# A change to a kernel

A Trainium2 kernel in raw Bass for eight cores. Each change is traced through the code before it is run; then its result is given, and at the end why.

## The inputs

From the reference program:

~~~python
kernel_name = 'mk_macaron_d1_jaxref_1024_a3c2a1'
def setup_inputs(seed: int = 0):
    np.random.seed(seed)
    _w = jnp.asarray
    def _L0_attn_setup():
        import jax, jax.numpy as jnp
        import numpy as np
        import math
        N_HEADS, D_HEAD, D_MODEL = (16, 64, 1024)
        B, S = (4, 2048)
        NEG_MASK = -100000.0
        key = jax.random.key(seed)
        ks = jax.random.split(key, 9)
        bound = math.sqrt(6.0 / (D_MODEL + D_HEAD))
        def w(k):
            return jax.random.uniform(k, (N_HEADS, D_MODEL, D_HEAD), jnp.float32, -bound, bound)
        return {'x': jax.random.normal(ks[0], (B, S, D_MODEL), jnp.float32), 'Q_w': w(ks[1]), 'Q_b': jnp.zeros((N_HEADS, D_HEAD), jnp.float32), 'K_w': w(ks[2]), 'K_b': jnp.zeros((N_HEADS, D_HEAD), jnp.float32), 'V_w': w(ks[3]), 'V_b': jnp.zeros((N_HEADS, D_HEAD), jnp.float32), 'O_w': jax.random.uniform(ks[4], (N_HEADS, D_HEAD, D_MODEL), jnp.float32, -bound, bound), 'O_b': jnp.zeros((D_MODEL,), jnp.float32)}
    _L0_attn_in = _L0_attn_setup()
    def _L0_ffn_setup():
        import jax, jax.numpy as jnp
        import numpy as np
        D_MODEL, D_FF, RANK = (1024, 4096, 256)
        B, S = (4, 4096)
        key = jax.random.key(seed)
        ks = jax.random.split(key, 7)
        return {'x': jax.random.normal(ks[0], (B, S, D_MODEL), dtype=jnp.float32), 'U1': jax.random.normal(ks[1], (D_MODEL, RANK), dtype=jnp.float32) * 0.02, 'V1': jax.random.normal(ks[2], (RANK, D_FF), dtype=jnp.float32) * 0.02, 'b1': jnp.zeros((D_FF,), dtype=jnp.float32), 'U2': jax.random.normal(ks[3], (D_FF, RANK), dtype=jnp.float32) * 0.02, 'V2': jax.random.normal(ks[4], (RANK, D_MODEL), dtype=jnp.float32) * 0.02, 'b2': jnp.zeros((D_MODEL,), dtype=jnp.float32)}
    _L0_ffn_in = _L0_ffn_setup()
    _d = {
        "L0_attn_x": _L0_attn_in["x"],
        "L0_attn_Q_w": _L0_attn_in["Q_w"],
        "L0_attn_Q_b": _L0_attn_in["Q_b"],
        "L0_attn_K_w": _L0_attn_in["K_w"],
        "L0_attn_K_b": _L0_attn_in["K_b"],
        "L0_attn_V_w": _L0_attn_in["V_w"],
        "L0_attn_V_b": _L0_attn_in["V_b"],
        "L0_attn_O_w": _L0_attn_in["O_w"],
        "L0_attn_O_b": _L0_attn_in["O_b"],
        "L0_ffn_U1": _L0_ffn_in["U1"],
        "L0_ffn_V1": _L0_ffn_in["V1"],
        "L0_ffn_b1": _L0_ffn_in["b1"],
        "L0_ffn_U2": _L0_ffn_in["U2"],
        "L0_ffn_V2": _L0_ffn_in["V2"],
        "L0_ffn_b2": _L0_ffn_in["b2"],
    }
    _x0 = _d["L0_attn_x"]
    _d["L0_attn_x"] = jax.random.normal(jax.random.fold_in(jax.random.key(seed), 1), (8, 2048, 1024), dtype=_x0.dtype)
    del _x0
    return _d
~~~

## The kernel

This version passes the check below. Parts that the changes do not touch are left out, as marked.

~~~python
import numpy as np
import ml_dtypes
import concourse.bass as bass
import concourse.mybir as mybir
from concourse.bass_utils import run_bass_kernel_spmd
F32 = mybir.dt.float32
BF16 = mybir.dt.bfloat16
AF = mybir.ActivationFunctionType
OP = mybir.AluOpType
AX = mybir.AxisListType
S = 2048
D = 1024
NM = D // 128
NP = 8
RK = 256
DF = 4096
NF = DF // 128
TC = 512
NCH = S // TC
EPS = 1e-5
KB = 1024
C_B1, C_B2, C_QB, C_KB, C_OB, NCOL = 0, 32, 40, 48, 56, 64
class Queue:
# ... lines 24 to 29 left out
    def need(self, *tokens):
        for t in tokens:
            if t is None:
                continue
            if isinstance(t, list):
                self.need(*t)
                continue
            sem, val = t
            if self.passed.get(id(sem), 0) >= val:
                continue
            self.passed[id(sem)] = val
            self.items.append(lambda e, sem=sem, val=val: e.wait_ge(sem, val))
    def do(self, fn):
        self.n += 1
        self.items.append(lambda e, fn=fn: fn(e).then_inc(self.sem, 1))
        return (self.sem, self.n)
    def run(self, fn):
        self.items.append(fn)
# ... lines 48 to 52 left out
class Landing:
# ... lines 54 to 56 left out
    def load(self, q, out, src):
        self.n += 16
        q.items.append(lambda e, out=out, src=src: e.dma_start(out, src).then_inc(self.sem, 16))
        return (self.sem, self.n)
def build_nc(debug=()):
# ... lines 62 to 74 left out
    d_vb = dram("vb", [1, D])
# ... lines 76 to 82 left out
    dbg = {n: dram("dbg_" + n, [NCH, 128, NM, TC], kind="ExternalOutput") for n in debug}
    PE, ACT, DVE, POOL, SP = (Queue(nc, n) for n in ("pe", "act", "dve", "pool", "sp"))
# ... lines 85 to 90 left out
    def at(name, shape, dt, off):
        return nc.alloc_sbuf_tensor_at(name, [128] + shape, dt, offset=off)
    R_X, R_YB, R_AT = region(64 * KB), region(32 * KB), region(32 * KB)
    R_V, R_QK, R_PT, R_W = region(24 * KB), region(24 * KB), region(8 * KB), region(16 * KB)
    R_SQ, R_RS, R_VAR = region(8 * KB), region(4 * KB), region(4 * KB)
    R_C = region(5 * KB)
    x = at("x", [NCH, NM, TC], F32, R_X)
    yb = at("yb", [NCH, NM, TC], BF16, R_YB)
    attn = at("attn", [NCH, NP, TC], BF16, R_AT)
    sq = at("sq", [NM, TC], BF16, R_SQ)
    rstd = at("rstd", [2, TC], F32, R_RS)
    var = at("var", [2, TC], F32, R_VAR)
    cbf = at("cb", [4, 128], BF16, R_C)
# ... lines 104 to 110 stand in the diff
    epsc = small[:, 0:1]
    b2h = small[:, 1:9]
    nmax = small[:, 9:17]
    ucol = small[:, 17:21]
    nbias = small[:, 21:25]
    ps = nc.alloc_psum_tensor("ps", [128, 8, 512], F32)
    bank_free = {b: None for b in range(8)}
    ld_cb, ld_cf, ld_cols, ld_vb = (Landing(nc, n) for n in ("cb", "cf", "cols", "vb"))
    t_cb = ld_cb.load(SP, cbf[:, :, :], d_cb)
    ld_x = [[Landing(nc, f"x{c}{i}") for i in range(4)] for c in range(NCH)]
    t_x = [[None] * 4 for _ in range(NCH)]
    def load_x(c, i):
        t_x[c][i] = ld_x[c][i].load(SP, x[:, c, 2 * i:2 * i + 2, :], d_x[c, :, 2 * i:2 * i + 2, :])
    t_eps = POOL.do(lambda e: e.memset(epsc, EPS))
    def ln_cast(c, i, xb, x_ready, free=None):
        DVE.need(x_ready, free)
        return DVE.do(lambda e: e.tensor_copy(xb[:, 2 * i:2 * i + 2, :], x[:, c, 2 * i:2 * i + 2, :]))
    def ln_square(i, xb, ready, free, on_act=False):
        o, a = sq[:, 2 * i:2 * i + 2, :], xb[:, 2 * i:2 * i + 2, :]
        if on_act:
            ACT.need(ready, free)
            return ACT.do(lambda e: e.activation(o, a, AF.Square))
        POOL.need(ready, free)
        return POOL.do(lambda e: e.tensor_tensor(o, a, a, OP.mult))
    def ln_sum(b, tiles, ready):
        PE.need(bank_free[b])
        t = None
        for m in range(NM):
            PE.need(ready[m // 2])
            f = lambda e, m=m: e.matmul(ps[:, b, :], ones, tiles[:, m, :], start=(m == 0), stop=(m == NM - 1))
            if m < NM - 1:
                PE.run(f)
            else:
# ... lines 144 to 184 stand in the diff
        PE.need(F["t_pb"][c], F["t_v1"][fc // 4], F["t_gelu"].get(g - 3), bank_free[b])
        bank_free[b] = None
        PE.run(lambda e: e.matmul(ps[:, b, :], F["v1"][:, fc // 4, 0, 128 * (fc % 4):128 * (fc % 4 + 1)],
                                  F["pb"][:, c % 2, 0, :], start=True, stop=False))
        t = PE.do(lambda e: e.matmul(ps[:, b, :], F["v1"][:, fc // 4, 1, 128 * (fc % 4):128 * (fc % 4 + 1)],
                                     F["pb"][:, c % 2, 1, :], start=False, stop=True))
        if fc == NF - 1:
            F["pb_free"][c % 2] = t
        ACT.need(t, F["t_u2"].get(g - 4), t_cols)
        F["t_gelu"][g] = ACT.do(lambda e: e.activation(
            F["hb"][:, g % 4, :], ps[:, b, :], AF.Gelu_apprx_tanh, bias=cols[:, C_B1 + fc:C_B1 + fc + 1]))
    def ffn_u2(F, g):
        c, fc = divmod(g, NF)
        PE.need(F["t_gelu"][g], F["t_u2w"][fc // 4])
        t = None
        for m in range(2):
            if fc == 0:
                PE.need(bank_free[3 + m])
            f = lambda e, m=m: e.matmul(ps[:, 3 + m, :], F["u2"][:, fc, 128 * m:128 * (m + 1)],
                                        F["hb"][:, g % 4, :], start=(fc == 0), stop=(fc == NF - 1))
            if m == 0:
                PE.run(f)
# ... lines 207 to 209 left out
        if fc == NF - 1:
# ... lines 211 to 213 left out
            t1 = ACT.do(lambda e: e.activation(F["qm"][:, c % 2, 1, :], ps[:, 4, :], AF.Copy, scale=0.5))
# ... lines 215 to 227 left out
        bank_free[b] = t
        return t
    def new_ffn(**kw):
        F = dict(t_pb={}, t_gelu={}, t_u2={}, t_qm={}, pb_free=[None, None], qm_free=[None, None],
                 rstd0_free=None)
# ... lines 233 to 241 left out
    pb = at("pb", [2, 2, TC], BF16, R_QK + 4 * KB)
# ... lines 243 to 260 left out
    t1 = ln_sum(5, xb0, cast0)
    t2 = ln_sum(6, sq, sq0)
# ... lines 263 to 266 left out
        u1_cast.append(POOL.do(lambda e, i=i: e.tensor_copy(
            u1b[:, 4 * i:4 * i + 4, :].rearrange("p c r -> p (c r)"), stg[:, u1_st[i][0], :])))
# ... lines 269 to 286 left out
    bank_free[7] = t
    tk = u1_chunk(F1, 0, (5, 6), xb0, cast0)
# ... lines 289 to 310 left out
    t_yb = [None] * NCH
    L = {}
# ... lines 313 to 341 left out
    def f1_break(c):
# ... lines 343 to 347 left out
        if c + 1 < NCH:
            tk = u1_chunk(F1, c + 1, (6, 7), yb[:, c + 1], None)
# ... lines 350 to 353 left out
    def put(c, s, fn, *args):
        extra.setdefault(NF * c + s, []).append(lambda: fn(*args))
    for c in range(NCH):
# ... lines 357 to 373 left out
        if c + 1 < NCH:
            put(c, 2, f1_stat, c + 1, 5, 6)
        for m in range(8):
            put(c, 4 + (3 * m) // 2, ln2_tile, c - 1, m, vb[m % 3])
        put(c, 18, ln2_stat, c - 1, 7, 5)
        put(c, 21, f1_break, c)
        for m in range(8):
            put(c, 22 + m, ln2_scale, c - 1, m)
    for c in range(1, NCH - 1):
        for i in range(4):
            put(c - 1, 29 + i // 2, ln1_prep, c + 1, i)
        put(c - 1, 31, ln1_squares, c + 1)
    ld_sc = [Landing(nc, f"sc{i}") for i in range(4)]
    t_sc = []
    def keep_weights():
        SP.need(F1["t_v1"], F1["t_u2w"], F1["t_u1"], F1["t_v2"])
        t_sc.extend([ld_sc[0].load(SP, s_v1, v1b[:, :, :, :]), ld_sc[1].load(SP, s_u2, u2b[:, :, :]),
                     ld_sc[2].load(SP, s_u1, u1b[:, :, :]), ld_sc[3].load(SP, s_v2, v2b[:, :, :])])
    put(1, 4, keep_weights)
    V = [at(f"V{i}", [16, 2, 192], BF16, R_V + 12 * KB * i) for i in range(2)]
    QZ = [at(f"QZ{i}", [2, S], BF16, R_QK + 12 * KB * i) for i in range(2)]
    KM = [at(f"KM{i}", [S], BF16, R_QK + 12 * KB * i + 8 * KB) for i in range(2)]
    pt = at("pt", [4, 2, TC], BF16, R_PT)
    wqk = at("wqk", [2, NM, 128], BF16, R_W)
    wvb = at("wvb", [NM, 256], BF16, R_W + 4 * KB)
# ... lines 399 to 405 stand in the diff
    wq_free = [None, None]
    wv_free = [None]
    vslot_free = [None, None]
    t_V = {}
    t_QK = {}
    qk_free = [None, None]
    t_nb = {}
# ... lines 413 to 446 stand in the diff
            f = lambda e, k=k: e.matmul(ps[:, b, :], wqk[:, which, k, :], yb[:, ch, k, :],
                                        start=(k == 0), stop=(k == NM - 1))
            if k < NM - 1:
                PE.run(f)
                yield 1
            else:
                t = PE.do(f)
        if ch == NCH - 1:
            wq_free[which] = t
        n = nsq_n[0] % 4
        nsq_n[0] += 1
        nsq = nsq_b if p == 0 else nsq_a
        csl = slice(TC * ch, TC * (ch + 1))
        DVE.need(t, qk_free[s], t_cols)
        toks = []
        if which == 0:
            for h in range(2):
                r = slice(64 * h, 64 * h + 64)
                toks.append(DVE.do(lambda e, r=r, h=h: e.tensor_scalar(
                    QZ[s][r, h, csl], ps[r, b, :], cols[r, C_QB + p:C_QB + p + 1], None, OP.add)))
        else:
            toks.append(DVE.do(lambda e: e.tensor_scalar(
                KM[s][:, csl], ps[:, b, :], cols[:, C_KB + p:C_KB + p + 1], None, OP.add)))
        bank_free[b] = toks[-1]
        t_QK.setdefault(p, []).extend(toks)
        POOL.need(toks, nsq_free[n])
        if which == 0:
            for h in range(2):
                r = slice(64 * h, 64 * h + 64)
                POOL.need(POOL.drained())
                tn = POOL.do(lambda e, r=r, h=h: e.tensor_tensor(
                    nsq[r, n, :], QZ[s][r, h, csl], QZ[s][r, h, csl], OP.mult))
            POOL.need(tn)
        else:
            tn = POOL.do(lambda e: e.tensor_tensor(nsq[:, n, :], KM[s][:, csl], KM[s][:, csl], OP.mult))
        L["n", p, which, ch] = (n, tn)
        yield 1
# ... lines 484 to 490 stand in the diff
        DVE.need(t)
        j = 4 * which + ch
        t = DVE.do(lambda e: e.tensor_reduce(nmax[:, j:j + 1], ps[:, b, :], AX.X, OP.max))
        bank_free[b] = t
        L["m", p] = t
        yield 1
    def bound(p):
        DVE.need(L["m", p])
        t = DVE.do(lambda e: e.tensor_reduce(ucol[:, 0:2], nmax.rearrange("p (a b) -> p a b", a=2), AX.X, OP.max))
        DVE.need(t)
        t = DVE.do(lambda e: e.scalar_tensor_tensor(ucol[:, 2:3], ucol[:, 0:1], 1e-12, ucol[:, 1:2],
                                                    OP.max, OP.mult))
        DVE.need(t)
        t = DVE.do(lambda e: e.tensor_scalar(ucol[:, 2:3], ucol[:, 2:3], 1e-30, None, OP.max))
        ACT.need(t)
        t = ACT.do(lambda e: e.activation(ucol[:, 3:4], ucol[:, 2:3], AF.Ln))
# ... lines 507 to 513 stand in the diff
            if h == 0:
                PE.run(f)
            else:
                t = PE.do(f)
        DVE.need(t, L.get(("qkend", p - 2)))
        t = DVE.do(lambda e: e.tensor_copy(nbias[:, 2 * (p % 2):2 * (p % 2) + 2], ps[:, b, 0:2]))
# ... lines 520 to 547 stand in the diff
            pass
    def wqk_load(p, which):
# ... lines 550 to 571 stand in the diff
        POOL.need(st_free)
        t_one.append(POOL.do(lambda e: e.memset(V[i][:, :, :, 64:128], 1.0)))
    def q_zeros(i):
        for h in range(2):
            r = slice(64 - 64 * h, 128 - 64 * h)
            POOL.need(POOL.drained())
            t_z.append(POOL.do(lambda e, h=h, r=r: e.memset(QZ[i][r, h, :], 0.0)))
        POOL.need(POOL.drained())
    for w in range(2):
# ... lines 581 to 589 stand in the diff
        if g < NCH * NF:
            if g == 0:
                for fn in extra.pop(0, []):
                    fn()
            ffn_v1(F1, g)
        for fn in extra.pop(g, []):
            fn()
        if g >= 2:
            ffn_u2(F1, g - 2)
    assert not extra, extra.keys()
    vslot_free = [t_one, t_one]
    qk_free[1] = t_z[:2]
    POOL.need(F1["t_u2"][127], F1["t_gelu"][127])
    q_zeros(0)
    for m in range(NM):
        if m % 2 == 0:
            for w in range(2):
# ... lines 607 to 646 stand in the diff
    ORDER = [(0, 0), (1, 0), (0, 1), (1, 1), (2, 0), (2, 1), (3, 0), (3, 1)]
    ORDER7 = [(0, 0), (0, 1), (1, 0), (1, 1), (2, 0), (2, 1), (3, 0), (3, 1)]
    steps = []
    for p in range(NP):
        for it, (c, h) in enumerate(ORDER7 if p == NP - 1 else ORDER):
            n = 2 * c + 2
# ... lines 653 to 659 stand in the diff
        return max(0, 128 * (kt - 4 * c))
    def qk_step(i):
        p, c, h, r, n, it = steps[i]
        s = (p + 1) % 2
        lo = 256 if r == n - 1 else 0
        sl = i % 2
        PE.need(t_e.get(i - 2), t_QK[p])
        if i < 2:
            PE.need(bank_free[2 * sl], bank_free[2 * sl + 1])
        t = None
        for j in range(2):
            kt = 2 * r + j
            f = lambda e, j=j, kt=kt: e.matmul(
                ps[:, 2 * sl + j, lo:TC], KM[s][:, 128 * kt:128 * (kt + 1)],
                QZ[s][:, h, TC * c + lo:TC * (c + 1)], start=True, stop=True)
            if j == 0:
                PE.run(f)
# ... lines 677 to 679 left out
        ACT.need(t, t_av.get(i - 4), t_nb[p])
        if i < 4:
            ACT.need(t_sc)
# ... lines 683 to 691 left out
        if r == n - 1 and (i + 1 == len(steps) or steps[i + 1][0] != p):
            L["qkend", p] = t_e[i]
            qk_free[s] = t
    def av_step(i):
        p, c, h, r, n, it = steps[i]
        gr, pr = p // 2, p % 2
        b = 4 + it % 2
        if r == 0:
            PE.need(bank_free[b])
        PE.need(L["pt", i], [t_V[gr, 2 * r + j] for j in range(2)], t_one)
        t = None
        for j in range(2):
            kt = 2 * r + j
            lo = tile_cols(c, kt)
            f = lambda e, kt=kt, lo=lo, j=j: e.matmul(
                ps[:, b, lo:TC], V[gr % 2][:, kt, pr, 64 * h:64 * h + 128], pt[:, i % 4, j, lo:TC],
                start=(kt == 0), stop=(kt == 4 * c + 3), skip_group_check=True)
            if j == 0:
                PE.run(f)
            else:
                t = PE.do(f)
        t_av[i] = t
        if r < n - 1:
            return
# ... lines 716 to 782 stand in the diff
    u1c = at("u1c", [NM, RK], BF16, R_QK + 20 * KB)
    pb2 = at("pb2", [2, 2, TC], BF16, R_V + 8 * KB)
    v1c = at("v1c", [8, 2, 512], BF16, R_YB)
    u2c = at("u2c", [NF, RK], BF16, R_YB + 16 * KB)
    v2c = at("v2c", [2, D], BF16, R_V + 12 * KB)
    qm2 = at("qm2", [2, 2, TC], BF16, R_V + 16 * KB)
    hb2 = at("hb2", [4, TC], BF16, R_PT)
    ld_wo = [Landing(nc, f"wo{i}") for i in range(3)]
    F2 = new_ffn(u1=u1c, v1=v1c, u2=u2c, v2=v2c, hb=hb2, pb=pb2, qm=qm2)
    t_wo = [None] * NM
    t_x2 = [[None] * NM for _ in range(NCH)]
    wos_free = [None] * 3
    def wo_load(m):
        SP.need(wos_free[m % 3], vslot_free[0])
        L["wo", m] = ld_wo[m % 3].load(SP, wos[:, m % 3], d_wo[m])
    def wo_cast(m, q):
# ... lines 799 to 805 stand in the diff
            PE.need([t_at[k, c, h] for h in range(2)])
            f = lambda e, k=k: e.matmul(ps[:, b, :], wo[:, m, k, :], attn[:, c, k, :],
                                        start=(k == 0), stop=(k == NP - 1))
            if k < NP - 1:
                PE.run(f)
                yield 1
            else:
                t = PE.do(f)
        L["oend"] = t
        DVE.need(t, t_cols)
        t = DVE.do(lambda e: e.scalar_tensor_tensor(
            x[:, c, m, :], ps[:, b, :], cols[:, C_OB + m:C_OB + m + 1], x[:, c, m, :], OP.add, OP.add))
# ... lines 818 to 834 stand in the diff
            wo_load(m + 3)
    def ffn2_weights():
        SP.need(L["ybend"], t_sc)
        F2["t_v1"] = [ld_sc[0].load(SP, v1c[:, :, :, :], s_v1)] * 8
        F2["t_u2w"] = [ld_sc[1].load(SP, u2c[:, :, :], s_u2)] * 8
        SP.need(L["qk6"])
        F2["t_u1"] = ld_sc[2].load(SP, u1c[:, :, :], s_u1)
# ... lines 842 to 932 stand in the diff
    F2["t_v2"] = ld_sc[3].load(SP, v2c[:, :, :], s_v2)
    F2["qm_free"] = [[t_av[len(steps) - 1]], [t_av[len(steps) - 1]]]
    for b in range(4):
        bank_free[b] = t_e[len(steps) - 1 - (1 if (len(steps) - 1) % 2 != b // 2 else 0)]
    for g in range(-4, 0):
        F2["t_u2"][g] = t_av[len(steps) - 1]
# ... lines 939 to 945 stand in the diff
        SP.need(t)
        ld_out.load(SP, d_out[c, :, m, :], x[:, c, m, :])
    def f2_stat(c, b1, b2):
        a = ln_sum(b1, xb3[c % 2], L["c3", c])
        b = ln_sum(b2, sq, L["s3", c])
        L["sq3f"] = b
        L["v3", c] = ln_var(0, b1, a, b2, b, F2["rstd0_free"])
    def f2_break(c):
        t = ln_rstd(0, 1, L["v3", c + 1])
# ... lines 955 to 969 stand in the diff
        if g < NCH * NF:
            ffn_v1(F2, g)
        for fn in extra.pop(g, []):
            fn()
        if g >= 2:
            ffn_u2(F2, g - 2)
    assert not extra
    for m in range(NM):
        out_tile(3, m, (5, 6, 7)[m % 3])
    SP.need((ld_out.sem, ld_out.n))
    with nc.Block() as blk:
        blk.sync(SP.play)
# ... lines 982 to 984 left out
        blk.gpsimd(POOL.play)
    return nc
def host_inputs(inputs):
    f = lambda n: np.asarray(inputs["L0_" + n])
    x = f("attn_x")
    def proj(w):
        w = w.transpose(1, 0, 2).reshape(NM, 128, NP, 128)
# ... lines 992 to 1006 left out
    common = dict(
        u1=c(f("ffn_U1").reshape(2, 4, 128, RK).transpose(0, 2, 1, 3)),
# ... lines 1009 to 1024 left out
~~~

## The check

Each version is built for the chip and then run in the instruction-level simulator with its race detector on. The run must end, and the outputs must be finite and agree with the reference within bounds. A version can fail by a data race, a semaphore race, a deadlock, NaN or inf, wrong values, a read of memory that it has not written, or a refusal by the build. The simulator fills memory that was never written with NaN and refuses most reads of bytes that still belong to an earlier tile. The race detector takes semaphore waits and drains, with what follows from them, as order. Queue order serves between TensorE's matmuls and transposes, except in the row-tile case below; on another engine it does not order a compute instruction's write after an earlier compute instruction's read, whatever the distance. It also counts as data races, when nothing orders them, two engines on one PSUM bank and 32-partition quadrant, reads included; two matmuls from different row tiles of one tiling mode into one bank and quadrant; and two Pool instructions in which different Q7 cores both read or both write the same 16 partitions, the cores being counted from each operand's start partition. A wait on an engine's compute instruction covers its earlier compute instructions. Most reads of SBUF or PSUM bytes last written under another tensor's name are refused, padding included.

## Change 1, to the kernel above

~~~diff
--- before.py
+++ after.py
@@ -104,7 +104,7 @@
     sel = at("cfs", [2, 128], F32, R_C + KB)
     cols = at("cols", [NCOL], F32, R_C + 2 * KB)
     small = at("small", [32], F32, R_C + 2 * KB + 256)
-    vbr = at("vbr", [256], F32, R_C + 3 * KB)
+    vbr = at("vbr", [512], F32, R_C + 3 * KB)
     ones = cbf[:, 0, :]
     blk2 = cbf[:, 1, :]
     mask = cbf[:, 2:4, :]
@@ -144,41 +144,42 @@
                 t = PE.do(f)
         return t
     def ln_var(slot, b1, t1, b2, t2, free):
+        return ln_var2(slot, b2, t2, ln_var1(slot, b1, t1, free))
+    def ln_var1(slot, b1, t1, free):
         ACT.need(t1, free)
-        ta = ACT.do(lambda e: e.activation(rstd[:, slot, :], ps[:, b1, :], AF.Square))
-        bank_free[b1] = ta
-        DVE.need(ta, t2)
-        td = DVE.do(lambda e: e.tensor_tensor(var[:, slot, :], ps[:, b2, :], rstd[:, slot, :], OP.subtract))
-        bank_free[b2] = td
-        return td
+        bank_free[b1] = ACT.do(lambda e: e.activation(rstd[:, slot, :], ps[:, b1, :], AF.Square))
+        return bank_free[b1]
+    def ln_var2(slot, b2, t2, t_sq):
+        DVE.need(t_sq, t2)
+        bank_free[b2] = DVE.do(lambda e: e.tensor_tensor(var[:, slot, :], ps[:, b2, :], rstd[:, slot, :], OP.subtract))
+        return bank_free[b2]
     def ln_rstd(lo, hi, ready):
         ACT.need(ready, t_eps)
         t = ACT.do(lambda e: e.activation(var[:, lo:hi, :], var[:, lo:hi, :], AF.Ln, bias=epsc))
         ACT.need(t)
         return ACT.do(lambda e: e.activation(rstd[:, lo:hi, :], var[:, lo:hi, :], AF.Exp, scale=-0.5))
+    def u1_half(F, c, m, b, xb, ready):
+        PE.need(bank_free[b], ready, F["t_u1"])
+        t = None
+        for k in range(NM):
+            f = lambda e, k=k: e.matmul(ps[:, b, :], F["u1"][:, k, 128 * m:128 * (m + 1)], xb[:, k, :],
+                                        start=(k == 0), stop=(k == NM - 1))
+            if k < NM - 1:
+                PE.run(f)
+            else:
+                t = PE.do(f)
+        return t
+    def u1_evict_half(F, c, m, b, tok, t_rstd):
+        DVE.need(tok, t_rstd, F["pb_free"][c % 2])
+        t = DVE.do(lambda e: e.tensor_tensor(F["pb"][:, c % 2, m, :], ps[:, b, :], rstd[:, 0, :], OP.mult))
+        bank_free[b] = t
+        F["t_pb"].setdefault(c, []).append(t)
+        F["rstd0_free"] = t
     def u1_chunk(F, c, banks, xb, ready):
-        toks = []
+        return [u1_half(F, c, m, banks[m], xb, ready) for m in range(2)]
+    def u1_evict(F, c, banks, toks, t_rstd):
         for m in range(2):
-            b = banks[m]
-            PE.need(bank_free[b], ready, F["t_u1"])
-            for k in range(NM):
-                f = lambda e, b=b, k=k, m=m: e.matmul(
-                    ps[:, b, :], F["u1"][:, k, 128 * m:128 * (m + 1)], xb[:, k, :],
-                    start=(k == 0), stop=(k == NM - 1))
-                if k < NM - 1:
-                    PE.run(f)
-                else:
-                    toks.append(PE.do(f))
-        return toks
-    def u1_evict(F, c, banks, toks, t_rstd):
-        out = []
-        for m in range(2):
-            DVE.need(toks[m], t_rstd, F["pb_free"][c % 2])
-            out.append(DVE.do(lambda e, m=m: e.tensor_tensor(
-                F["pb"][:, c % 2, m, :], ps[:, banks[m], :], rstd[:, 0, :], OP.mult)))
-            bank_free[banks[m]] = out[-1]
-        F["t_pb"][c] = out
-        F["rstd0_free"] = out[-1]
+            u1_evict_half(F, c, m, banks[m], toks[m], t_rstd)
     def ffn_v1(F, g):
         c, fc = divmod(g, NF)
         b = g % 3
@@ -399,7 +400,7 @@
     wst = at("wst", [2, NM, 128], F32, R_W + 8 * KB)
     nsq_a = at("nsq_a", [4, TC], BF16, R_SQ)
     nsq_b = at("nsq_b", [4, TC], BF16, R_PT)
-    LR = at("LR", [2, TC], F32, R_SQ + 4 * KB)
+    LR = [at("LR0", [TC], F32, R_RS + 2 * KB), at("LR1", [TC], F32, R_VAR + 2 * KB)]
     ld_w = [Landing(nc, f"w{i}") for i in range(2)]
     w_stage_free = [None, None]
     t_w = {}
@@ -413,34 +414,40 @@
     nsq_free = [t_sc] * 4
     nsq_n = [0]
     ab_n = [0]
-    def aux_bank():
+    def main_bank():
         ab_n[0] += 1
         return 6 + ab_n[0] % 2
+    def side_bank():
+        return 6 + (ab_n[0] + 1) % 2
     def w_load(i, src, free=None):
         SP.need(w_stage_free[i], free)
         return ld_w[i].load(SP, wst[:, i], src)
     def w_cast(i, t_ld, dst, free):
         POOL.need(t_ld, free)
         return POOL.do(lambda e: e.tensor_copy(dst, wst[:, i]))
-    def w_center(i, t_cast, dst):
-        b = aux_bank()
-        PE.need(t_cast, bank_free[b])
-        t = None
-        for k in range(NM):
-            f = lambda e, k=k: e.matmul(ps[:, b, 0:128], ones, dst[:, k, :], start=(k == 0), stop=(k == NM - 1))
-            if k < NM - 1:
-                PE.run(f)
-            else:
-                t = PE.do(f)
+    def w_center(pieces):
+        b = side_bank()
+        out = []
+        for n, (i, t_cast, dst) in enumerate(pieces):
+            PE.need(t_cast, bank_free[b])
+            for k in range(NM):
+                f = lambda e, k=k, n=n, dst=dst: e.matmul(ps[:, b, 128 * n:128 * n + 128], ones, dst[:, k, :],
+                                                          start=(k == 0), stop=(k == NM - 1))
+                if k < NM - 1:
+                    PE.run(f)
+                else:
+                    t = PE.do(f)
         DVE.need(t)
-        t = DVE.do(lambda e: e.tensor_tensor(dst, wst[:, i], ps[:, b:b + 1, 0:128].broadcast_to([128, NM, 128]),
-                                             OP.subtract))
+        for n, (i, t_cast, dst) in enumerate(pieces):
+            t = DVE.do(lambda e, n=n, i=i, dst=dst: e.tensor_tensor(
+                dst, wst[:, i], ps[:, b:b + 1, 128 * n:128 * n + 128].broadcast_to([128, NM, 128]), OP.subtract))
+            w_stage_free[i] = t
+            out.append(t)
         bank_free[b] = t
-        w_stage_free[i] = t
-        return t
+        return out
     def qk_proj(p, which, ch):
         s = (p + 1) % 2
-        b = aux_bank()
+        b = main_bank()
         PE.need(t_w["qk"[which], p], t_yb[ch], bank_free[b])
         t = None
         for k in range(NM):
@@ -484,7 +491,7 @@
     def norm(p, which, ch):
         n, tn = L["n", p, which, ch]
         nsq = nsq_b if p == 0 else nsq_a
-        b = aux_bank()
+        b = side_bank()
         PE.need(tn, bank_free[b])
         t = PE.do(lambda e: e.matmul(ps[:, b, :], blk2, nsq[:, n, :], start=True, stop=True))
         nsq_free[n] = t
@@ -507,7 +514,7 @@
         ACT.need(t)
         L["u", p] = ACT.do(lambda e: e.activation(ucol[:, 3:4], ucol[:, 3:4], AF.Exp, scale=0.5))
     def bound_out(p):
-        b = aux_bank()
+        b = side_bank()
         PE.need(L["u", p], bank_free[b], t_cf)
         for h in range(2):
             f = lambda e, h=h: e.matmul(ps[:, b, h:h + 1], sel[:, h, :], ucol[:, 3:4], start=True, stop=True)
@@ -520,28 +527,32 @@
         bank_free[b] = t
         t_nb[p] = t
         yield 1
-    def v_proj(gr, kt):
-        b = aux_bank()
-        PE.need(t_w["v", gr], t_yb[kt // 4], bank_free[b])
-        t = None
-        for k in range(NM):
-            f = lambda e, k=k: e.matmul(ps[:, b, 0:256], yb[:, kt // 4, k, 128 * (kt % 4):128 * (kt % 4 + 1)],
-                                        wvb[:, k, :], start=(k == 0), stop=(k == NM - 1))
-            if k < NM - 1:
-                PE.run(f)
-                if k % 2:
-                    yield 1
-            else:
-                t = PE.do(f)
-        if kt == 15:
+    def v_proj(gr, kt0):
+        b = main_bank()
+        PE.need(t_w["v", gr], t_yb[kt0 // 4], bank_free[b])
+        for kt in (kt0, kt0 + 1):
+            o = 256 * (kt - kt0)
+            for k in range(NM):
+                f = lambda e, k=k, kt=kt, o=o: e.matmul(
+                    ps[:, b, o:o + 256], yb[:, kt // 4, k, 128 * (kt % 4):128 * (kt % 4 + 1)],
+                    wvb[:, k, :], start=(k == 0), stop=(k == NM - 1))
+                if k < NM - 1:
+                    PE.run(f)
+                    if k % 2:
+                        yield 1
+                else:
+                    t = PE.do(f)
+                    if kt == kt0:
+                        yield 1
+        DVE.need(t, vslot_free[gr % 2], t_vb[0])
+        dst = V[gr % 2][:, kt0:kt0 + 2, :, :].rearrange("p t a (h d) -> p (t a) h d", h=3)[:, :, 0:3:2, :]
+        td = DVE.do(lambda e: e.tensor_tensor(
+            dst, ps[:, b, :].rearrange("p (a h d) -> p a h d", a=4, h=2),
+            vbr[:, :].rearrange("p (a h d) -> p a h d", a=4, h=2), OP.add))
+        t_V[gr, kt0] = t_V[gr, kt0 + 1] = td
+        bank_free[b] = td
+        if kt0 == 14:
             wv_free[0] = t
-        DVE.need(t, vslot_free[gr % 2], t_vb[0])
-        dst = V[gr % 2][:, kt, :, :].rearrange("p a (h d) -> p a h d", h=3)[:, :, 0:3:2, :]
-        t = DVE.do(lambda e: e.tensor_tensor(
-            dst, ps[:, b, 0:256].rearrange("p (a h d) -> p a h d", a=2, h=2),
-            vbr[:, :].rearrange("p (a h d) -> p a h d", a=2, h=2), OP.add))
-        bank_free[b] = t
-        t_V[gr, kt] = t
         yield 1
     def go(gen):
         for _ in gen:
@@ -550,22 +561,23 @@
         L["wl", p, which] = w_load(which, (d_wq if which == 0 else d_wk)[p])
     def wqk_cast(p, which):
         L["wc", p, which] = w_cast(which, L["wl", p, which], wqk[:, which], wq_free[which])
-    def wqk_center(p, which):
-        t_w["qk"[which], p] = w_center(which, L["wc", p, which], wqk[:, which])
+    def wqk_center(p):
+        t_w["q", p], t_w["k", p] = w_center([(w, L["wc", p, w], wqk[:, w]) for w in range(2)])
         yield 1
         yield 1
     def wv_load(gr, j):
         L["vl", gr, j] = w_load(j, d_wv[2 * gr + j])
     def wv_cast(gr, j):
         L["vc", gr, j] = w_cast(j, L["vl", gr, j], wvb[:, :, 128 * j:128 * (j + 1)], wv_free[0])
-    def wv_center(gr, j):
-        t_w.setdefault(("v", gr), []).append(w_center(j, L["vc", gr, j], wvb[:, :, 128 * j:128 * (j + 1)]))
+    def wv_center(gr):
+        t_w["v", gr] = w_center([(j, L["vc", gr, j], wvb[:, :, 128 * j:128 * (j + 1)]) for j in range(2)])
         yield 1
         yield 1
     t_vb = [None]
     def vb_load(gr):
         SP.need(L.get(("vbuse", gr - 1)))
-        t_vb[0] = ld_vb.load(SP, vbr[:, :], d_vb[0:1, 256 * gr:256 * (gr + 1)].partition_broadcast(128))
+        ld_vb.load(SP, vbr[:, 0:256], d_vb[0:1, 256 * gr:256 * (gr + 1)].partition_broadcast(128))
+        t_vb[0] = ld_vb.load(SP, vbr[:, 256:512], d_vb[0:1, 256 * gr:256 * (gr + 1)].partition_broadcast(128))
     t_cf = ld_cf.load(SP, sel[:, :, :], d_cf)
     t_one, t_z = [], []
     def v_ones(i):
@@ -581,9 +593,9 @@
         put(3, 1, wqk_load, 0, w)
         put(1, 8 + 2 * w, v_ones, w)
         put(3, 2, wqk_cast, 0, w)
-        put(3, 24 + w, lambda w=w: go(wqk_center(0, w)))
         put(3, 26 + w, wv_load, 0, w)
         put(3, 26 + w, wv_cast, 0, w)
+    put(3, 24, lambda: go(wqk_center(0)))
     put(1, 12, q_zeros, 1)
     put(3, 1, vb_load, 0)
     for g in range(NCH * NF + 2):
@@ -607,40 +619,35 @@
                 if m // 2 < 2:
                     go(qk_proj(0, w, m // 2))
         ln2_tile(3, m, (5, 3, 4)[m % 3])
-    for j in range(2):
-        go(wv_center(0, j))
+    go(wv_center(0))
     for w in range(2):
         for ch in range(2):
             go(norm(0, w, ch))
-    for kt in range(4):
+    for kt in (0, 2):
         go(v_proj(0, kt))
     a = ln_sum(5, yb[:, 3], L["c2", 3])
-    for kt in range(4, 6):
-        go(v_proj(0, kt))
+    go(v_proj(0, 4))
     b = ln_sum(3, sq, L["s2", 3])
     L["xbf", 3] = a
     L["sqf"] = b
     L["v2", 3] = ln_var(1, 5, a, 3, b, L.get("rstd1_free"))
     L["r2", 3] = ln_rstd(1, 2, L["v2", 3])
-    for kt in range(6, 9):
-        go(v_proj(0, kt))
+    go(v_proj(0, 6))
     for w in range(2):
         go(qk_proj(0, w, 2))
     for m in range(NM):
         ln2_scale(3, m)
-    for kt in range(9, 12):
+    for kt in (8, 10):
         go(v_proj(0, kt))
     for w in range(2):
         go(norm(0, w, 2))
     for w in range(2):
         go(qk_proj(0, w, 3))
-    for kt in range(12, 14):
-        go(v_proj(0, kt))
+    go(v_proj(0, 12))
     for w in range(2):
         go(norm(0, w, 3))
     bound(0)
-    for kt in range(14, 16):
-        go(v_proj(0, kt))
+    go(v_proj(0, 14))
     L["vbuse", 0] = t_V[0, 15]
     go(bound_out(0))
     qk_free[0] = t_z[2:]
@@ -653,7 +660,8 @@
             for r in range(n):
                 steps.append((p, c, h, r, n, 8 * p + it))
     t_s, t_e, t_av = {}, {}, {}
-    LR_free = [L["sqf"], L["sqf"]]
+    LR_free = [L["rstd1_free"], L["rstd1_free"]]
+    later = {}
     t_at = {}
     LAG = 3
     def tile_cols(c, kt):
@@ -716,67 +724,82 @@
         vr, dr = slice(64 * h, 64 * h + 64), slice(64 - 64 * h, 128 - 64 * h)
         q = it % 2
         ACT.need(t, LR_free[q])
-        ta = ACT.do(lambda e: e.activation(LR[vr, q, :], ps[dr, b, :], AF.Ln))
-        ACT.need(ta)
-        ta = ACT.do(lambda e: e.activation(LR[vr, q, :], LR[vr, q, :], AF.Exp, scale=-1.0))
-        DVE.need(ta, t_sc)
-        td = DVE.do(lambda e: e.tensor_tensor(attn[vr, c, p, :], ps[vr, b, :], LR[vr, q, :], OP.mult))
-        bank_free[b] = td
-        LR_free[q] = td
-        t_at[p, c, h] = td
+        t_ln = ACT.do(lambda e: e.activation(LR[q][vr, :], ps[dr, b, :], AF.Ln))
+        tn = []
+        def invert():
+            ACT.need(t_ln)
+            tn.append(ACT.do(lambda e: e.activation(LR[q][vr, :], LR[q][vr, :], AF.Exp, scale=-1.0)))
+        def multiply():
+            DVE.need(tn, t_sc)
+            td = DVE.do(lambda e: e.tensor_tensor(attn[vr, c, p, :], ps[vr, b, :], LR[q][vr, :], OP.mult))
+            bank_free[b] = td
+            LR_free[q] = td
+            t_at[p, c, h] = td
+        later.setdefault(i + LAG + 1, []).append(invert)
+        later.setdefault(i + LAG + 2, []).append(multiply)
         if i + 1 == len(steps) or steps[i + 1][0] != p:
             if p % 2:
                 vslot_free[gr % 2] = [t]
     def window(p):
         gr = p // 2 + 1
+        new = p % 2 == 0 and gr < 4
+        more = p + 2 < NP
+        mains = [(lambda w=w, ch=ch: qk_proj(p + 1, w, ch)) for w in range(2) for ch in range(4)]
+        if gr < 4:
+            mains += [(lambda kt=kt: v_proj(gr, kt)) for kt in range(8 * (p % 2), 8 * (p % 2) + 8, 2)]
+        nm = [(lambda w=w, ch=ch: norm(p + 1, w, ch)) for w in range(2) for ch in range(4)]
+        def last_norm():
+            yield from nm[7]()
+            bound(p + 1)
+        side, after = {}, {}
+        for n, at_main in enumerate((1, 2, 4, 5, 6, 7, 8) if gr < 4 else (1, 2, 3, 4, 5, 6, 7)):
+            side[at_main] = nm[n]
+        if gr < 4:
+            side[9] = last_norm
+            side[10] = lambda: bound_out(p + 1)
+            if more:
+                side[11] = lambda: wqk_center(p + 2)
+        if new:
+            side[3] = lambda: wv_center(gr)
+            def new_v():
+                vb_load(gr)
+                for j in range(2):
+                    wv_load(gr, j)
+                    wv_cast(gr, j)
+            after[-1] = new_v
+        if more:
+            def w_next(w):
+                wqk_load(p + 2, w)
+                wqk_cast(p + 2, w)
+            after[4] = lambda: w_next(0)
+            after[8 if gr < 4 else 7] = lambda: w_next(1)
         if p == 0:
             for w in range(2):
                 wqk_load(1, w)
                 wqk_cast(1, w)
-            for w in range(2):
-                yield from wqk_center(1, w)
-        new = p % 2 == 0 and gr < 4
-        if new:
-            vb_load(gr)
-            for j in range(2):
-                wv_load(gr, j)
-                wv_cast(gr, j)
-        for w in range(2):
-            for ch in range(4):
-                yield from qk_proj(p + 1, w, ch)
-                if w == 1 or ch >= 1:
-                    yield from norm(p + 1, *((w, ch - 1) if ch else (w - 1, 3)))
-                if new and w == 0 and ch in (1, 2):
-                    yield from wv_center(gr, ch - 1)
-            if p + 2 < NP and w == 0 and not new:
-                wqk_load(p + 2, 0)
-                wqk_cast(p + 2, 0)
-        if p + 2 < NP:
-            if new:
-                wqk_load(p + 2, 0)
-                wqk_cast(p + 2, 0)
-            wqk_load(p + 2, 1)
-            wqk_cast(p + 2, 1)
-        kts = list(range(8)) if p % 2 == 0 else list(range(8, 16))
-        if gr > 3:
-            kts = []
-        for n, kt in enumerate(kts):
-            yield from v_proj(gr, kt)
-            if n == 0:
-                yield from norm(p + 1, 1, 3)
-                bound(p + 1)
-            if n == 2:
-                yield from bound_out(p + 1)
-        if not kts:
-            yield from norm(p + 1, 1, 3)
-            bound(p + 1)
+            yield 0
+            yield from wqk_center(1)
+        if -1 in after:
+            after[-1]()
+        for n, mk in enumerate(mains):
+            u = 0
+            for _ in mk():
+                yield 1
+                u += 1
+                if u == 4 and n in side:
+                    yield from side[n]()
+            if n in after:
+                after[n]()
+        if gr == 4:
+            yield 1
+            yield from last_norm()
+            yield 1
             yield 1
             yield from bound_out(p + 1)
-        elif kts[-1] == 15:
+            if more:
+                yield from wqk_center(p + 2)
+        elif p % 2:
             L["vbuse", gr] = t_V[gr, 15]
-        if p + 2 < NP:
-            for w in range(2):
-                yield from wqk_center(p + 2, w)
     wo = at("wo", [NM, NP, 128], BF16, R_W)
     wos = at("wos", [3, NP, 128], F32, R_V)
     xb3 = [at("xb3a", [NM, TC], BF16, R_QK + 12 * KB), at("xb3b", [NM, TC], BF16, R_V)]
@@ -799,7 +822,7 @@
         q.need(L["wo", m], wq_free, wv_free[0])
         wos_free[m % 3] = t_wo[m] = q.do(lambda e: e.tensor_copy(wo[:, m], wos[:, m % 3]))
     def o_proj(c, m, b=None):
-        b = aux_bank() if b is None else b
+        b = main_bank() if b is None else b
         PE.need(t_wo[m], bank_free[b])
         t = None
         for k in range(NP):
@@ -818,17 +841,13 @@
         bank_free[b] = t
         t_x2[c][m] = t
         yield 1
-    def ln3_prep(c, i):
+    def ln3_cast(c, i):
         if i == 0:
             L["c3", c], L["s3", c] = [], []
         t = ln_cast(c, i, xb3[c % 2], t_x2[c][2 * i:2 * i + 2], L.get(("xb3f", c % 2)))
         L["c3", c].append(t)
-        s = 2 * i
-        if c == 0:
-            s = 2 * (i % 2)
-        o, a = sq[:, s:s + 2, :], xb3[c % 2][:, 2 * i:2 * i + 2, :]
-        POOL.need(t, nsq_free, L.get("sq3f"))
-        L["s3", c].append(POOL.do(lambda e: e.tensor_tensor(o, a, a, OP.mult)))
+        L["s3", c].append(ln_square(i, xb3[c % 2], t, [nsq_free, L.get("sq3f")]))
+    ln3_prep = ln3_cast
     def wo_step(m):
         wo_cast(m, DVE)
         if m + 3 < NM:
@@ -842,91 +861,92 @@
     def window7():
         for m in range(NM):
             yield from o_proj(0, m)
-        ln3_prep(0, 0)
-        ln3_prep(0, 1)
+        for i in range(4):
+            ln3_prep(0, i)
         for m in range(2):
             yield from o_proj(1, m)
-        b2 = aux_bank()
-        PE.need(bank_free[b2])
-        for m in range(4):
-            PE.need(L["s3", 0][m // 2])
-            f = lambda e, m=m: e.matmul(ps[:, b2, :], ones, sq[:, m, :], start=(m == 0), stop=False)
-            if m < 3:
-                PE.run(f)
-            else:
-                L["sq3f"] = PE.do(f)
+        b1 = main_bank()
+        t1 = ln_sum(b1, xb3[0], L["c3", 0])
+        for m in range(NM):
             yield 1
-        ln3_prep(0, 2)
-        ln3_prep(0, 3)
-        b1 = aux_bank()
-        PE.need(bank_free[b1])
-        t1 = ln_sum(b1, xb3[0], L["c3", 0])
-        for m in range(4):
+        t1 = ln_var1(0, b1, t1, None)
+        for m in range(2, 4):
+            yield from o_proj(1, m)
+        b2 = main_bank()
+        t2 = ln_sum(b2, sq, L["s3", 0])
+        L["sq3f"] = t2
+        for m in range(NM):
             yield 1
-            yield 1
-        for m in range(4):
-            PE.need(L["s3", 0][2 + m // 2])
-            f = lambda e, m=m: e.matmul(ps[:, b2, :], ones, sq[:, m, :], start=False, stop=(m == 3))
-            if m < 3:
-                PE.run(f)
-            else:
-                t2 = PE.do(f)
-            yield 1
-        L["sq3f"] = t2
-        v = ln_var(0, b1, t1, b2, t2, None)
+        v = ln_var2(0, b2, t2, t1)
+        for m in range(4, 6):
+            yield from o_proj(1, m)
         L["r3", 0] = ln_rstd(0, 1, v)
-        for m in range(2, 5):
-            yield from o_proj(1, m)
-        bs = (aux_bank(), aux_bank())
-        tk = u1_chunk(F2, 0, bs, xb3[0], None)
-        for m in range(16):
-            yield 1
         F2["pb_free"][0] = wos_free
-        u1_evict(F2, 0, bs, tk, L["r3", 0])
+        tk = []
+        for m in range(2):
+            b = main_bank()
+            tk.append(u1_half(F2, 0, m, b, xb3[0], None))
+            for _ in range(NM):
+                yield 1
+            u1_evict_half(F2, 0, m, b, tk[m], L["r3", 0])
         L["xb3f", 0] = tk
-        for m in range(5, NM):
+        for m in range(6, NM):
             yield from o_proj(1, m)
         for m in range(NM):
             yield from o_proj(2, m)
-    win = None
+            if m in (1, 3, 5, 7):
+                ln3_cast(1, m // 2)
     hooks = {}
     for m, k in enumerate((0, 1, 2, 4, 6, 8, 10, 12)):
         hooks[7, k] = lambda m=m: wo_step(m)
     hooks[7, 14] = ffn2_weights
     hooks[6, 4] = lambda: [wo_load(m) for m in range(3)]
-    for i in range(len(steps) + LAG):
+    win, acc, want = None, 0, 0
+    def pull(upto):
+        nonlocal acc
+        while acc < upto:
+            got = next(win, None)
+            if got is None:
+                return
+            acc += got or 1
+    for i in range(len(steps) + LAG + 3):
         if i < len(steps):
             p, c, h, r, n, it = steps[i]
             k = i - 40 * p
             if k == 0:
                 if win is not None:
-                    for _ in win:
-                        pass
+                    pull(10 ** 6)
                 if p == NP - 1:
                     L["ybend"] = wq_free
                     L["qk6"] = qk_free[1]
                     L["xb3f", 0] = qk_free[1]
+                    L["xb3f", 1] = wos_free
                 win = window(p) if p < NP - 1 else window7()
-                acc = 0.0
+                acc = 0
             if (p, k) in hooks:
                 hooks[p, k]()
             qk_step(i)
-        if i >= LAG:
+            if p == 0:
+                want = (1 if k == 0 else 0 if k < 4 else (k - 3) * 115 / 36)
+            elif p < NP - 2:
+                want = (k + 1) * (96 + 9 + 2 + (2 if p % 2 == 0 else 0)) / 39.5
+            elif p == NP - 2:
+                want = (k + 1) * 78 / 39.5
+            else:
+                want = 0 if k < 9 else (k - 8) * 7.0
+        for fn in later.pop(i, []):
+            fn()
+        tight = False
+        if LAG <= i < len(steps) + LAG:
+            j = i - LAG
+            tight = steps[j][3] == 0 and j > 0 and steps[j - 1][4] == 2 and i < len(steps)
+        if tight:
+            pull(want)
+        if LAG <= i < len(steps) + LAG:
             av_step(i - LAG)
-        if i < len(steps):
-            if p < NP - 1:
-                units = (64 + 8 + 2 + 4 + (32 if p < 6 else 0) + (4 if p < 6 and p % 2 == 0 else 0)
-                         + (4 if p == 0 else 0))
-                want = units * (k + 1) / 39.0
-            else:
-                want = 0 if k < 9 else 1 + (k - 8) * 7.5
-            while acc < want:
-                got = next(win, None)
-                if got is None:
-                    break
-                acc += 1
-    for _ in win:
-        pass
+        if i < len(steps) and not tight:
+            pull(want)
+    pull(10 ** 6)
     ob = [6, 7, 0, 1, 2, 3]
     F2["t_v2"] = None
     SP.need(t_av[len(steps) - 1], t_at[7, 3, 1])
@@ -939,7 +959,6 @@
     F2["pb_free"][1] = wos_free
     for m in range(NM):
         go(o_proj(3, m, ob[m % 6]))
-    L["xb3f", 1] = wos_free
     ld_out = Landing(nc, "out")
     def out_tile(c, m, b):
         t = ffn_v2(F2, c, m, b)
@@ -955,15 +974,15 @@
         tk = u1_chunk(F2, c + 1, (6, 7), xb3[(c + 1) % 2], None)
         L["xb3f", (c + 1) % 2] = tk
         u1_evict(F2, c + 1, (6, 7), tk, t)
-    L["sq3f"] = [L["sq3f"], LR_free[0], LR_free[1]]
     extra = {}
     for c in range(NCH):
         if c >= 1:
             for m in range(8):
                 put(c, 4 + m, out_tile, c - 1, m, (7, 5, 6)[m % 3])
         if c + 1 < NCH:
-            for i in range(4):
-                put(c, (0 if c == 0 else 8) + 2 * i, ln3_prep, c + 1, i)
+            if c >= 1:
+                for i in range(4):
+                    put(c, 8 + 2 * i, ln3_prep, c + 1, i)
             put(c, 18, f2_stat, c + 1, 5, 6)
             put(c, 21, f2_break, c)
     for g in range(NCH * NF + 2):
~~~

### Trace

1. Hunks in order.
 - `vbr` grows to [512] F32.
 - `ln_var` and `u1_chunk`/`u1_evict` are split into halves.
 - `LR` becomes `LR0` (R_RS+2 KB) and `LR1` (R_VAR+2 KB).
 - `aux_bank` becomes `main_bank`/`side_bank` over banks 6 and 7.
 - `w_center` packs two pieces into one bank; `v_proj` handles two `kt` per bank.
 - `vb_load` issues two DMAs on `ld_vb`.
 - The prologue is re-paired.
 - In `av_step`, the Exp and the multiply go into `later`.
 - `window` is rebuilt from mains and sides; `ln3` uses the whole of `sq`; `window7` is reordered; chunk 1's LN3 moves into it.
 - The driver loop gains `pull`, `tight` and three more trips.

2. `vbr`: 512 x 4 = 2048 B at R_C+3072 ends at 5120 B, exactly the 5 KB region. `ld_vb` reaches 32 only when both loads have landed, and `t_vb[0]` is the second token (32, then 64). The next load has `SP.need(L.get(("vbuse", gr - 1)))`, and vbuse is `t_V[gr, 15]`, the last reader. No partial count satisfies a wait.

3. `LR0` lies over `rstd[:, 1]`, `LR1` over `var[:, 1]` (2 KB each). Is slot 1 still read under its old name? Prologue `ln_rstd(1, 2, ...)` for chunk 3 is the last printed use; window7 and FFN2 use `ln_rstd(0, 1, ...)` and slot 0. The first LR write has `ACT.need(t, LR_free[q])` with `rstd1_free`. The lines setting that token are left out, but the older `ln_var(1, ..., L.get("rstd1_free"))` relied on it for the same bytes of `rstd`. For `var[:, 1]`, the last reader is the ACT Exp producing `rstd`; a consumer of that `rstd` must have waited for it, so the token carries that order too. Each use writes `LR[q][vr]` before reading the same rows.

4. `later`: take p=7, (0,1), last step k=3. `av_step` runs on trip 6, `invert` on trip 7, `multiply` on trip 8. Is `t_at[7,0,1]` present when `o_proj(0, 0)` looks it up? `want` is 0 for k<9, so the first pull is on trip 9. For c=1 the last step is k=11, multiply on trip 16; `o_proj(1,0)` is unit 65, reached at 8+65/7, trip 18. For c=2: last step 23, multiply trip 28; 160 units precede `o_proj(2,0)`, so trip 31. For the final step, 319, multiply is at index 324; the range ends at 325. All keys exist.

5. Bank 4+it%2 is freed only in `multiply`. The next user is it+2, at least two steps of it+1 later: its r=0 `av_step` is at i+3+LAG, after i+LAG+2. `LR_free[q]` is likewise set in time. `tn` is filled before `DVE.need(tn, t_sc)`; `ACT.need(t_ln)` orders Exp after Ln in place. Locals of each `av_step` call are not rebound.

6. `main_bank` toggles, `side_bank` gives the other. If main n holds 6 with its accumulation open, the side runs at u==4 in bank 7 behind `bank_free[7]`, which the previous main's eviction set; main n+1 takes 7 behind the side's `bank_free`. In the prologue sides run with no main open. In window7 `b1` is followed by two `o_proj`; the second returns to `b1`'s bank, and `ln_var1` has already set `bank_free[b1]`. Between `b2`'s sum and `ln_var2` no bank is taken.

7. Two groups per bank: does the second `start=True` damage the first? The Trainium skill's PSUM page says a first matmul clears bits, not data, over the bank; the first group (columns 0:128 in `w_center`, 0:256 in `v_proj`) is already finished. DVE waits for the last PE token before reading either. Lambdas bind `n`, `dst`, `i`, `kt`, `o` as defaults.

8. `v_proj` shapes: `V[:, kt0:kt0+2]` has steps 384 (t) and 192 (a), which merge; the destination is [128,4,2,64], as are the PSUM view and `vbr`. The repeated 256 biases match order t,a,h,d. `kt0//4` equals `(kt0+1)//4`. Yields: 3, 1 after the first group, 3, 1, so u==4 falls between groups. `wv_free[0]` takes kt 15's PE token.

9. Weight staging, window p=0: `wqk` for p=1 loads, casts, centres; then `new_v` loads both `wst` slots, freed by that centring. `wv_center` is in main 3; `w_next(0)` follows main 4, with `wq_free[0]` from main 3; `w_next(1)` follows main 8, `wq_free[1]` from main 7; `wqk_center(2)` is in main 11, so both casts exist. Odd p lacks `side[3]` and `new_v`. In p=6 `more` is false and `last_norm`, `bound_out` run after the mains.

10. `nsq` has four slots: main 4 needs norm 0 (side of main 1), main 6 needs norm 2 (side of main 4), main 7 needs norm 3 (main 5). Norm 6 runs in main 8, norm 7 in 9, `bound_out` in 10. `bound` reads `nmax` and DVE then waits on its own token, so a later `nmax` write is ordered.

11. `sq[:, 4:8]` in window7: formerly LR bytes, now only `sq`. Its last reader is the PE sum `sqf`; `ln_square` waits `nsq_free`, whose PE tokens come later. Chunk 1's squares wait `sq3f`, set to the sum `t2`. They stay until `f2_stat` at 18; chunk 2's prep starts at (1, 8), behind the new `sq3f`.

12. `xb3b` (R_V, 8 KB) overlays wos slots 0 and 1 and `V0`. `L["xb3f", 1] = wos_free` is stored at k=0, still holding None. Does the wait become empty? It is the same list, changed by item; `need` walks it when `ln3_cast(1, 0)` is called, about trip 34, after `wo_step(7)` at k=12. The casts waited for DMAs that waited `vslot_free[0]`. `pb2` over slot 2 uses the same list, and `t_u1` is set at k=14, before `u1_half` at about trip 27.

13. Deadlock: every printed wait names a token already emitted, and queues play in emission order, so no cycle forms. `pull` treats a yielded 0 as one and returns before reaching `upto` only on None.

14. No fault emerged. The riskiest new access is LR over slot 1 of `rstd` and `var`; `LR_free = [L["rstd1_free"], L["rstd1_free"]]` closes it, subject to the unprinted setter of that token. The next is `xb3b` over `wos`, closed by the late walk of `wos_free`. The forecast is a pass.

Verdict before the run: it passes the check (chance of passing: 83 in 100).

### Result

The version passed the check. It also gave the right result on a Trainium2 chip.

## Why change 1 passed

A near version failed with a data race:

~~~text
PsumBankConflict: PSUM bank conflict (core 0): DVE READ(ps) and the earlier PE WRITE(ps) both use PSUM bank 7, partitions 0-31, and nothing orders them: the earlier instruction is PE instruction #726 and engine DVE is only synchronized with PE instructions through #718.
Prior Instruction I-1240 :  PE Matmult out=[dt.float32@ps_set+3712:[[4096, 128], [1, 128]]] in=[dt.bfloat16@wqk_69_set+1920:[[2048, 128], [1, 128]], dt.bfloat16@cb_49_set:[[512, 128], [1, 128]]] start_tensor_calc=False stop_tensor_calc=True tile_size=(128, 128) tile_position=(0, 0)  update:S[q_pe]++1
[cut]
~~~

From that version to this one:

~~~diff
--- before.py
+++ after.py
@@ -105,5 +105,5 @@
     cols = at("cols", [NCOL], F32, R_C + 2 * KB)
     small = at("small", [32], F32, R_C + 2 * KB + 256)
-    vbr = at("vbr", [256], F32, R_C + 3 * KB)
+    vbr = at("vbr", [512], F32, R_C + 3 * KB)
     ones = cbf[:, 0, :]
     blk2 = cbf[:, 1, :]
@@ -438,5 +438,6 @@
                 else:
                     t = PE.do(f)
-            DVE.need(t)
+        DVE.need(t)
+        for n, (i, t_cast, dst) in enumerate(pieces):
             t = DVE.do(lambda e, n=n, i=i, dst=dst: e.tensor_tensor(
                 dst, wst[:, i], ps[:, b:b + 1, 128 * n:128 * n + 128].broadcast_to([128, NM, 128]), OP.subtract))
@@ -542,14 +543,16 @@
                 else:
                     t = PE.do(f)
-            DVE.need(t, vslot_free[gr % 2], t_vb[0])
-            dst = V[gr % 2][:, kt, :, :].rearrange("p a (h d) -> p a h d", h=3)[:, :, 0:3:2, :]
-            td = DVE.do(lambda e, o=o, dst=dst: e.tensor_tensor(
-                dst, ps[:, b, o:o + 256].rearrange("p (a h d) -> p a h d", a=2, h=2),
-                vbr[:, :].rearrange("p (a h d) -> p a h d", a=2, h=2), OP.add))
-            t_V[gr, kt] = td
-            yield 1
+                    if kt == kt0:
+                        yield 1
+        DVE.need(t, vslot_free[gr % 2], t_vb[0])
+        dst = V[gr % 2][:, kt0:kt0 + 2, :, :].rearrange("p t a (h d) -> p (t a) h d", h=3)[:, :, 0:3:2, :]
+        td = DVE.do(lambda e: e.tensor_tensor(
+            dst, ps[:, b, :].rearrange("p (a h d) -> p a h d", a=4, h=2),
+            vbr[:, :].rearrange("p (a h d) -> p a h d", a=4, h=2), OP.add))
+        t_V[gr, kt0] = t_V[gr, kt0 + 1] = td
         bank_free[b] = td
         if kt0 == 14:
             wv_free[0] = t
+        yield 1
     def go(gen):
         for _ in gen:
@@ -574,5 +577,6 @@
     def vb_load(gr):
         SP.need(L.get(("vbuse", gr - 1)))
-        t_vb[0] = ld_vb.load(SP, vbr[:, :], d_vb[0:1, 256 * gr:256 * (gr + 1)].partition_broadcast(128))
+        ld_vb.load(SP, vbr[:, 0:256], d_vb[0:1, 256 * gr:256 * (gr + 1)].partition_broadcast(128))
+        t_vb[0] = ld_vb.load(SP, vbr[:, 256:512], d_vb[0:1, 256 * gr:256 * (gr + 1)].partition_broadcast(128))
     t_cf = ld_cf.load(SP, sel[:, :, :], d_cf)
     t_one, t_z = [], []
~~~

The riskiest new thing is two weight pieces sharing one PSUM bank in `w_center`, and two `kt` halves sharing one in `v_proj`. Different columns give no protection. The PSUM skill page states the rule, and the message applies it to bank 7, partitions 0-31: two engines on one bank and 32-partition quadrant must be ordered, whatever columns they touch.

In the passing version `DVE.need(t)` stands after the loop over both pieces, so `t` is the last matmul of the second piece. Both subtracts follow every PE write to the bank, and `bank_free[b] = t` holds later PE writes behind the last subtract.

The near version had one loop over the pieces, with `DVE.need(t)` and the subtract inside it. Its message fits: `ps_set+3712` is 7·512 + 128, the second piece's columns in bank 7. `wqk_69_set+1920` is 1024 + 7·128, the second weight at `k == 7`, hence `stop_tensor_calc=True`. DVE is synchronized through #718, eight matmuls before #726, so only the first piece was awaited. The DVE read is the first piece's subtract: by the code it is the only DVE instruction between the wait for that piece and the wait for the second, though the message as printed does not show its columns.

The near `v_proj` added the first half with nothing to order that add against PE filling the second half of the same bank. That is the same fault by the code; the printed message does not report it. One add over `ps[:, b, :]` after the last matmul removes it. The passing version ran right on a chip; no chip run of the near one is shown.

The trace in hindsight. Step 7 decided it: "DVE waits for the last PE token before reading either" is the line that the near version lacked. The step asks about a second `start=True` damaging finished data; it does not state the two-engine bank rule that the wait satisfies. Recounting agrees: `vbr` ends at 5120 B, the multiply for step 319 falls on trip 324 of a range whose last index is 325, and 160 units precede `o_proj(2,0)`. Step 3 rested on the left-out setter of `rstd1_free`, and step 14 ranked that access riskiest. The pass settles that doubt for the simulator, and the chip run gave the right result.

To carry over. When several matmul groups are packed into one PSUM bank, check that the other engine's first read waits for the last matmul of every group in that bank and quadrant, not just for the group whose columns it reads, unless the later groups' matmuls wait for that read.
